# A change to a kernel

A Trainium2 kernel in raw Bass. Each change is traced through the code before it is run; then its result is given, and at the end why.

## The inputs

From the reference program:

~~~python
kernel_name = 'mk_perceiver_d2_seqx_r2_e4c3b0'
~~~

The reference program's inputs, by name, type and shape:

~~~text
x: float32 [1, 512, 512]
ctx_1024: float32 [1, 8192, 512]
mask_BxS2_bk0: bool [1, 8192]
mask_Bx1xSxS2_ik1: int32 [1, 1, 512, 8192]
L0_xattn_Wq: float32 [512, 512]
L0_xattn_bq: float32 [512]
L0_xattn_Wkv: float32 [1024, 512]
L0_xattn_bkv: float32 [1024]
L0_xattn_qn_w: float32 [32]
L0_xattn_qn_b: float32 [32]
L0_xattn_kn_w: float32 [32]
L0_xattn_kn_b: float32 [32]
L0_xattn_Wo: float32 [512, 512]
L0_xattn_bo: float32 [512]
L0_attn_w_qkv: float32 [512, 1536]
L0_attn_b_qkv: float32 [1536]
L0_attn_w_out: float32 [512, 512]
L0_attn_b_out: float32 [512]
L0_ffn_router: float32 [512, 8]
L0_ffn_W1: float32 [8, 512, 2048]
L0_ffn_W2: float32 [8, 2048, 512]
L1_xattn_Wq: float32 [512, 512]
L1_xattn_bq: float32 [512]
L1_xattn_Wk: float32 [512, 512]
L1_xattn_bk: float32 [512]
L1_xattn_Wv: float32 [512, 512]
L1_xattn_bv: float32 [512]
L1_xattn_Wo: float32 [512, 512]
L1_xattn_bo: float32 [512]
L1_attn_cantor_coords: float32 [1024]
L1_attn_Wq: float32 [512, 512]
L1_attn_Wk: float32 [512, 512]
L1_attn_Wv: float32 [512, 512]
L1_attn_Wo: float32 [512, 512]
L1_attn_bo: float32 [512]
L1_ffn_Wg: float32 [512, 8]
L1_ffn_W1: float32 [8, 512, 1024]
L1_ffn_W2: float32 [8, 1024, 512]
~~~

## The kernel

This version passes the check below. Parts that the changes do not touch are left out, as marked.

~~~python
from contextlib import ExitStack
import numpy as np
import concourse.bass as bass
from concourse import mybir
F32 = mybir.dt.float32
BF16 = mybir.dt.bfloat16
I32 = mybir.dt.int32
U8 = mybir.dt.uint8
ALU = mybir.AluOpType
ACT = mybir.ActivationFunctionType
AX = mybir.AxisListType
P = 128
D = 512
T = 512
NQ = T // P
DC = D // P
# ... lines 17 to 72 left out
class Attention:
    def __init__(self, name, wq, wk, wv, wo, bo, fixed=None, count=None, norm=False, row_mask=False,
# ... lines 75 to 78 left out
        self.norm = norm
        self.row_mask = row_mask
# ... lines 81 to 84 left out
        if fixed is not None:
# ... lines 86 to 89 left out
        self.order = list(range(KT_))[::-1] if fixed == 0 else list(range(KT_))
        self.bq, self.bk, self.bv = [f"{name}_b{x}" if name != "L1a" else "zero" for x in "qkv"]
class Chip:
    pass
def blocks_to_do(eng, m, L):
    if L.fixed is not None:
        return 1
    return eng.value_load(m.CTL[0:1, L.count:L.count + 1], min_val=0, max_val=NB)
UNWAITED = []
def wait_alone(eng, sem, value):
    eng.wait_ge(sem, value)
    eng.sem_inc(UNWAITED[0], 1)
def to_raise(m, loops, further={}):
# ... lines 103 to 105 left out
    m.raises += [(sem, 1 + further.get(sem, 0)) for sem in fresh]
    return 1
def raise_all(nc, m):
# ... lines 109 to 111 left out
    for sem, amount in raises:
        nc.gpsimd.sem_inc(sem, amount)
def one(j):
    return slice(j, j + 1) if isinstance(j, int) else bass.ds(j, 1)
def first_iterations(nc, i):
    return nc.s_assert_within(i, 0, NB // 4 - 1, skip_runtime_bounds_check_because="inside If(i < NB // 4)")
def active_loop(eng, n, body, also=None):
    with eng.Fori(0, NB // 4) as group:
        with eng.If(group * 4 < n):
            with eng.Fori(0, 4) as j:
# ... lines 122 to 124 left out
                if also is not None:
                    also(i)
def over_blocks(eng, L, n, body):
    if L.fixed is not None:
# ... lines 129 to 131 left out
def active_blocks(nc, m, tag, count):
# ... lines 133 to 136 left out
    class Parts:
# ... lines 138 to 149 left out
        def vector(dve):
# ... lines 151 to 164 left out
            v.tensor_scalar(LST, m.ramp[0:NB, 1:NB + 1], POS, F, ALU.is_equal, ALU.mult).then_inc(steps_done, 1)
# ... lines 166 to 169 left out
        def tensor(pe):
# ... lines 171 to 176 left out
            t.matmul(m.bank[3][0:1, 1:1 + NB], m.index[0:NB, 0:1], LST, start=True, stop=True).then_inc(products_done, 1)
    return Parts
def unmasked_blocks(nc, m, tag, unmasked, count):
    steps_done, products_done = m.sem(tag + "_dve"), m.sem(tag + "_pe")
    F, POS, LST, RF = m.small[0:NB, 80:81], m.small[0:NB, 82:83], m.small[0:NB, 84:84 + NB], m.small[:, 116:120]
    class Parts:
        listed, listed_at = steps_done, 12
        @staticmethod
        def vector(dve):
# ... lines 186 to 195 left out
            v.tensor_scalar(m.RN[:, :], m.RA[:, :], NEG, None, ALU.mult).then_inc(steps_done, 1)
            v.tensor_scalar(m.RNROW[:, :], m.RAROW[:, :], NEG, None, ALU.mult).then_inc(steps_done, 1)
# ... lines 198 to 202 left out
            v.tensor_scalar(LST, m.ramp[0:NB, 1:NB + 1], POS, F, ALU.is_equal, ALU.mult).then_inc(steps_done, 1)
# ... lines 204 to 207 left out
        def tensor(pe):
# ... lines 209 to 223 left out
            t.matmul(m.bank[3][0:1, 1:1 + NB], m.index[0:NB, 0:1], LST, start=True, stop=True).then_inc(products_done, 1)
    return Parts
def normalised_rows(nc, m, tag):
    steps_done, std_ready, transposed, copied = m.sem(tag + "_ln"), m.sem(tag + "_ln_sqrt"), m.sem(tag + "_ln_tr"), m.sem(tag + "_ln_xnt")
    ST, MV, SD = m.small[:, 0:24], m.small[:, 24:32], m.small[:, 32:36]
    class Parts:
        ready = copied
        @staticmethod
        def vector(dve):
# ... lines 233 to 243 left out
            for t in range(NQ):
                v.tensor_scalar(m.XN[:, t, :], m.X[:, t, :], MV[:, 2 * t:2 * t + 1], SD[:, t:t + 1],
                                ALU.subtract, ALU.mult).then_inc(steps_done, 1)
# ... lines 247 to 269 left out
def normalised_tiles(nc, m, n, turned):
# ... lines 271 to 273 left out
    class Parts:
        ready = copied
        @staticmethod
        def vector(dve, q):
# ... lines 278 to 286 left out
            v.tensor_scalar(m.XN[:, q, :], m.X[:, q, :], MV[:, 2 * q:2 * q + 1], SD[:, q:q + 1],
                            ALU.subtract, ALU.mult).then_inc(steps_done, 1)
# ... lines 289 to 306 left out
def centre(dve, v, W, MW, centred, x):
    Wg = W[:, :, x * P:(x + 1) * P].rearrange("p c (h f) -> p c h f", f=HD)
    mean = MW[:, DC * G * x:DC * G * (x + 1)].rearrange("p (c h) -> p c h", h=G)
    v.tensor_reduce(mean, Wg, AX.X, ALU.add).then_inc(centred, 1)
    dve.wait_ge(centred, 3 * x + 1)
    v.tensor_scalar(mean, mean, 1.0 / HD, None, ALU.mult).then_inc(centred, 1)
    dve.wait_ge(centred, 3 * x + 2)
    v.tensor_tensor(Wg, Wg, mean.unsqueeze(3).to_broadcast([P, DC, G, HD]), ALU.subtract).then_inc(centred, 1)
def rows(g, n=HD):
    return slice(HD * g, HD * g + n)
def row_maxima(nc, m, L):
    n = L.name + "_max"
    dyn, norm = L.fixed is None, L.norm
    N = normalised_rows(nc, m, n) if dyn and not L.keys_begun else None
    U = unmasked_blocks(nc, m, n + "_blocks", m.UNMASKED[:, :, :], L.lists) if L.lists is not None else None
    S = active_blocks(nc, m, n + "_active", L.count) if L.first else None
    keys_centred = m.sem(n + "_wk_centred", norm)
    whole = dyn and not L.row_mask
    counting = norm
    wq_loaded, wv_loaded = m.sem(n + "_wq", norm), m.sem(n + "_wv", not L.keys_begun)
    steps_done, centred = m.sem(n + "_dve"), m.sem(n + "_centred", norm)
    q_projected, q_read = m.sem(n + "_qproj"), m.sem(n + "_qread")
    biases_read, query_ready = (m.sem(n + x, norm) for x in ("_bmean", "_qfull"))
    q_variance, q_root, q_inverse, q_spread, q_scaled = (m.sem(n + x, norm) for x in ("_qvar", "_qroot", "_qrstd", "_qspread", "_qscaled"))
# ... lines 331 to 336 stand in the diff
    v_projected, v_read = m.sem(n + "_vproj"), m.sem(n + "_vread")
    scores_ready, scores_taken, bias_ready = m.sem(n + "_scores"), m.sem(n + "_taken"), m.sem(n + "_bias", dyn)
    squared, inverse_ready, keys_final = m.sem(n + "_sq", norm), m.sem(n + "_rstd", norm), m.sem(n + "_kfull", dyn)
    maxima_done, mask_summed = m.sem(n + "_block", whole), m.sem(n + "_summed", L.row_mask)
    first_context = [m.sem(f"{n}_ctx_first{d}", norm) for d in range(DC)]
    values_stored = [m.sem(f"{n}_vstored{kb}", dyn) for kb in range(KT_)]
    keys_stored = [m.sem(f"{n}_kstored{c}", dyn) for c in range(DC)]
    count_loaded, counted = [m.sem(f"{n}_count_mask{u}", counting) for u in range(4)], m.sem(n + "_counted", counting)
    NS = DC * NQ
    QF = m.QF
    KSRC, VSRC = (m.CT, m.CTV) if dyn else (m.XNT, m.XNT)
    NK = DC + 1 if norm else DC
    values_list = [("v", kb, d) for kb in range(KT_) for d in range(DC)]
    beside, beside_last = ([("k", c, d) for c in range(DC) for d in range(DC)] + values_list), values_list
    if not dyn:
        beside_last = [(x, c, d) for c in range(1, DC) for x in "kq" for d in range(DC)] + values_list
    def after_quad(k, todo, first=0):
        k, n = k - first, NS - first
        return todo[k * len(todo) // n:(k + 1) * len(todo) // n] if k >= 0 else []
    VAR_AFTER, INVERSE_AFTER, SPREAD_AFTER = 8, (9, 10), 11
    order = list(range(NS))
    if norm:
        order.insert(SPREAD_AFTER + 1, "spread")
    NPAIR = 2 * len(order)
    PRE = 2 if norm else 0
    begun = L.keys_begun
# ... lines 363 to 368 stand in the diff
    def first_pair(i):
        return i * NPAIR + PRE + B
    def chunk_scored(i, c):
        return first_pair(i) + 2 * (order.index(c * NQ + NQ - 1) + 1)
    def spread_pair(i):
        return first_pair(i) + 2 * order.index("spread")
    def value_bank(kb):
        return m.bank[7 - kb % 2] if dyn else m.bank[6 + kb % 2]
    def block_of(eng, j):
        at = slice(L.count + 1 + j, L.count + 2 + j) if isinstance(j, int) else bass.ds(j + (L.count + 1), 1)
        return bass.ds(eng.value_load(m.CTL[0:1, at], min_val=0, max_val=NB - 1), 1)
    class Parts:
        @staticmethod
        def sync(sp):
            if S:
                sp.wait_ge(S.listed, S.listed_at)
            nb = blocks_to_do(sp, m, L)
            def load_context(j, t, sem):
                sp.dma_start(t[:, :, :], m.d["ctx"][block_of(sp, j)].rearrange("a p c k -> (a p) c k")).then_inc(sem, 16)
            def load_mask(j):
                b = block_of(sp, j)
                if L.row_mask:
                    sp.dma_start(m.MI[:, :, :], m.d["mask_q"][b].rearrange("a p t k -> (a p) t k")).then_inc(mask_loaded, 16)
                else:
                    sp.dma_start(m.KMW[:, :], m.d["keymask"][b].to_broadcast([P, KB // 4])).then_inc(mask_loaded, 16)
            def keep_keys(j, c):
                wait_alone(sp, keys_final, j * DC + c + 1 + B)
                sp.dma_start(m.KSAVE[one(j), :, c, :].rearrange("a p n -> (a p) n"), m.KF[:, c, :]).then_inc(keys_stored[c], 16)
# ... lines 397 to 399 left out
            if dyn and not begun:
# ... lines 401 to 405 left out
            if dyn and not begun:
                load_mask(0)
            for t, src, sem in ((m.WQ, L.wq, wq_loaded), (m.WV, L.wv, wv_loaded)):
                if not begun and (dyn or t is m.WV):
                    sp.dma_start(t[:, :, :], m.d[src].rearrange("(c p) n -> p c n", p=P)).then_inc(sem, 16)
            if not dyn:
                sp.dma_start(m.MB[:, :, :], m.d["biases"][L.fixed, 0]).then_inc(mask_loaded, 16)
# ... lines 413 to 415 left out
                    sp.wait_ge(m.bias_loaded, 16 * BIAS_PARTS[L.fixed])
                    sp.dma_start(m.XS[:, :], m.d["zeros"].to_broadcast(list(m.XS.shape))).then_inc(slots_cleared, 16)
                    sp.wait_ge(slots_cleared, 16)
                return nb
            sp.wait_ge(k_projected, DC + B)
            with sp.If(nb > 1):
                load_context(1, m.CT, context_loaded)
            if begun:
                with sp.If(nb < 2):
                    load_context(0, m.CT, context_loaded)
            sp.wait_ge(q_projected, DC)
            load_context(0, m.CTV, values_context)
            for c in range(DC):
                keep_keys(0, c)
            def load_counted(i):
                with sp.If(i < NB // 4):
                    i4 = first_iterations(nc, i)
                    wait_alone(sp, counted, i * 4 * NQ + B)
                    for u in range(4):
                        sp.dma_start(m.COUNT[u], m.d["mask_q"][bass.ds(i4 * 4 + u, 1)].rearrange("a p t k -> (a p) t k")).then_inc(count_loaded[u], 16)
            def body(i):
# ... lines 437 to 443 stand in the diff
                        load_context(i + 2, m.CT, context_loaded)
                    keep_values(i, 0)
                    keep_values(i, 1)
                    for c in range(DC - 1):
                        keep_keys(i + 1, c)
                    keep_values(i, 2)
                    keep_values(i, 3)
                    with sp.If(i + 2 < nb):
                        load_context(i + 1, m.CTV, values_context)
                    keep_keys(i + 1, DC - 1)
# ... lines 454 to 459 stand in the diff
            return nb
        @staticmethod
        def tensor(pe):
            if S:
                S.tensor(pe)
            t = nc.tensor
            def project_keys(j, x, d):
                bank = m.bank[6 + x % 2] if dyn else m.bank[6]
                if x == 0 and norm and isinstance(j, int):
                    pe.wait_ge(first_context[d], 16 + B)
                if d == 0:
                    if x == 0 and dyn and not (norm and isinstance(j, int)):
                        pe.wait_ge(context_loaded, j * 16 + 16 + B)
                        if not isinstance(j, int):
                            pe.wait_ge(v_read, (j - 1) * KT_ + B)
                    if dyn:
                        pe.wait_ge(k_read, j * NK + max(0, x - 1) + B)
                    elif x:
                        pe.wait_ge(k_read, x)
                n0 = T // 2 if x == 0 and not dyn else 0
                last = t.matmul(bank[:, n0:], m.WK[:, d, x * P:(x + 1) * P], KSRC[:, d, n0:], start=d == 0, stop=d == DC - 1)
                if d == DC - 1:
                    last.then_inc(k_projected, 1)
            def project_queries(c, d):
# ... lines 484 to 488 left out
                n0 = T // 2 if c == 0 and not dyn else (NQ - 1) * P if c < 2 and begun else 0
# ... lines 490 to 492 left out
            def variances(j):
                pe.wait_ge(k_read, j * NK + DC - 1 + B)
# ... lines 495 to 498 left out
            def project_values(i, kb, d, keys_before, tokens):
                if d == 0:
                    if kb == 0:
                        if tokens is m.CTV and dyn:
                            pe.wait_ge(values_context, i * 16 + 16 + B)
                        if tokens is m.CT:
# ... lines 505 to 507 left out
                        pe.wait_ge(k_read, keys_before * NK - (NK - DC) + B)
                    elif kb == 1:
                        if dyn:
                            pe.wait_ge(k_read, keys_before * NK + B)
# ... lines 512 to 518 left out
            def spread(j, before, at):
                pe.wait_ge(inverse_ready, j * 4 + 4 + B)
                for half in range(2):
                    pe.wait_ge(scores_taken, before + max(0, 2 * at - 2 + half))
                    for e in range(2):
                        c = 2 * half + e
                        last = t.matmul(m.pair[(2 * at + half) % 3][:, e, :], m.head_rows[rows(c), :], m.RSTD[rows(c), :],
                                        start=True, stop=True)
                    last.then_inc(scores_ready, 1)
            def quad(i, at, k):
                c, q = k // NQ, k % NQ
                k0, k1 = L.keys_of[q]
                if q == 0:
                    pe.wait_ge(query_ready if norm else q_read, c + 1)
                    pe.wait_ge(keys_final if dyn else k_read, i * DC + c + 1 + B)
                for half in range(2):
                    pe.wait_ge(scores_taken, first_pair(i) + max(0, 2 * at - 2 + half))
                    for e in range(2):
                        g = 2 * half + e
                        last = t.matmul(m.pair[(2 * at + half) % 3][:, e, k0:k1], QF[rows(g), c, q * P:(q + 1) * P],
                                        m.KF[rows(g), c, k0:k1], start=True, stop=not whole)
                    if not whole:
                        last.then_inc(scores_ready, 1)
                if not whole:
                    return
                if k == 0:
                    pe.wait_ge(bias_ready, i + 1 + B)
                for half in range(2):
                    for e in range(2):
                        g = 2 * half + e
                        last = t.matmul(m.pair[(2 * at + half) % 3][:, e, :], m.PICK[rows(g, 4), :], m.KEYROW[rows(g, 4), :],
                                        start=False, stop=True)
                    last.then_inc(scores_ready, 1)
# ... lines 552 to 554 left out
            def scores(i, ahead):
                for at, k in enumerate(order if ahead else range(NS)):
                    if k == "spread":
                        spread(i + 1, first_pair(i), at)
# ... lines 559 to 608 left out
            if not begun:
# ... lines 610 to 618 left out
            if norm:
                pe.wait_ge(inverse_ready, 4 + B)
                for half in range(2):
                    for e in range(2):
                        c = 2 * half + e
                        last = t.matmul(m.pair[1 + half][:, e, :], m.head_rows[rows(c), :], m.RSTD[rows(c), :], start=True, stop=True)
                    last.then_inc(scores_ready, 1)
                pe.wait_ge(k_read, NK + B)
# ... lines 627 to 630 left out
            else:
                pe.wait_ge(centred, 3 * DC)
                project_queries(3, 0)
                pe.wait_ge(scores_taken, PRE + B)
# ... lines 635 to 639 left out
            if not begun:
# ... lines 641 to 645 left out
            def body(i):
                with pe.If(i + 1 < nb):
                    scores(i, True)
                with pe.If(i + 1 >= nb):
                    if begun:
# ... lines 651 to 656 left out
        def scalar(act, at_last):
# ... lines 658 to 666 left out
            def keys(j, c):
                if dyn:
                    act.wait_ge(keys_final, j * DC + B)
                act.wait_ge(k_projected, j * NK + c + 1 + B)
# ... lines 671 to 674 left out
                a.activation((m.KW if dyn else m.KF)[:, c, :], bank, ACT.Identity, bias=b).then_inc(k_read, 1)
            def key_roots(j):
                act.wait_ge(k_projected, j * NK + DC + 1 + B)
                a.activation(m.RSTD, m.bank[6], ACT.Sqrt, bias=m.EPS[:, :]).then_inc(k_read, 1)
            def finish_keys(j, c, free):
                act.wait_ge(scores_taken, (B if free is None else spread_pair(free)) + c // 2 + 1)
                act.wait_ge(keys_stored[c], j * 16 + B)
                if free is not None:
                    act.wait_ge(scores_ready, chunk_scored(free, c))
                a.activation(m.KF[:, c, :], m.KW[:, c, :], ACT.Identity, bias=m.vec("kn_b")[:, 0:1],
                             scale=m.vec("kn_w")[:, 0:1]).then_inc(keys_final, 1)
# ... lines 686 to 713 left out
                return nb
            if not begun:
                act.wait_ge(steps_done, 6)
                keys(0, 0)
                N.root(act)
                for c in range(1, DC - 1):
                    keys(0, c)
                N.copies(act)
                keys(0, DC - 1)
                key_roots(0)
                squared_query(0)
                squared_query(1)
                query_roots(0)
                finish_keys(0, 0, None)
                finish_keys(0, 1, None)
                finish_keys(0, 2, None)
                squared_query(2)
                finish_keys(0, 3, None)
                finish_query(0)
                finish_query(1)
                squared_query(3)
# ... lines 735 to 743 stand in the diff
                    masked(i)
                def count_one(u):
                    if counting:
                        with act.If(i < NB // 4):
                            count(first_iterations(nc, i), u)
                with act.If(i + 1 < nb):
                    keys(i + 1, 0)
                    keys(i + 1, 1)
                    count_one(0)
                    keys(i + 1, 2)
                    count_one(1)
                    keys(i + 1, 3)
                    if norm:
                        key_roots(i + 1)
                    count_one(2)
                    values(i, 0)
                    values(i, 1)
                    if norm:
                        for c in range(DC - 1):
                            finish_keys(i + 1, c, i)
                    values(i, 2)
# ... lines 765 to 774 left out
            def count_four(i):
                with act.If(i >= nb):
                    with act.If(i < NB // 4):
                        for u in range(4):
                            count(first_iterations(nc, i), u)
            active_loop(act, nb, body, count_four if counting else None)
            return nb
        @staticmethod
        def gpsimd(pool):
            g = nc.gpsimd
            if S:
                pool.wait_ge(q_projected, DC)
            g.memset(m.NMX, 0.0).then_inc(slots_zeroed, 1)
            pool.wait_ge(slots_zeroed, 1)
            g.memset(m.NMX.rearrange("p (a w) -> p a w", w=HD)[:, :, 3:4], 1.0).then_inc(slots_zeroed, 1)
            if not dyn:
                return 1
            if begun:
                pool.wait_ge(scores_taken, 2 + PRE + B)
            for c in range(DC):
                g.memset(m.PSUMS[c], 0.0).then_inc(zeroed, 1)
            g.memset(m.OACC[:, :, :], 0.0).then_inc(zeroed, 1)
# ... lines 797 to 816 stand in the diff
        def vector(dve, at_last):
            if S:
                S.vector(dve)
            nb = blocks_to_do(dve, m, L)
            v = nc.vector
            def invert(j, part):
                dve.wait_ge(k_read, j * NK + DC + 1 + B)
                s = m.RSTD[:, P * part:P * part + P]
                v.reciprocal(s, s).then_inc(inverse_ready, 1)
            def scale(before, at):
                for half in range(2):
# ... lines 828 to 841 stand in the diff
                dve.wait_ge(mask_loaded, i * 16 + 16 + B)
                v.tensor_scalar(m.KEYROW, m.KM[:, 0:KB], m.mask_factor, m.mask_offset, ALU.mult, ALU.add).then_inc(bias_ready, 1)
            def scale_query(c):
                dve.wait_ge(q_spread, c + 1)
# ... lines 846 to 854 stand in the diff
                    dve.wait_ge(bias_ready, i + 1 + B)
                else:
                    dve.wait_ge(mask_loaded, 16)
                for at, k in enumerate(order if ahead else range(NS)):
                    if k == "spread":
                        scale(first_pair(i), at)
                        continue
                    c, q = k // NQ, k % NQ
                    k0, k1 = L.keys_of[q]
                    for half in range(2):
                        h = G * c + 2 * half
                        at_pair = first_pair(i) + 2 * at + half
                        pair = m.pair[(2 * at + half) % 3]
                        if whole:
# ... lines 869 to 874 stand in the diff
                        for e in range(2):
                            mx = m.MX[:, H * q + h + e:H * q + h + e + 1]
                            last = v.tensor_tensor_reduce(m.JUNK[:, 2 * half + e, k0:k1], pair[:, e, k0:k1], bias, 1.0, mx,
                                                          ALU.add, ALU.max, mx)
                        last.then_inc(scores_taken, 1)
                    if norm and k == 0:
                        with dve.If(i < 1):
                            scale_query(2)
                            scale_query(3)
                    if ahead and norm and k in INVERSE_AFTER:
                        for part in range(2):
                            invert(i + 1, 2 * INVERSE_AFTER.index(k) + part)
                if whole:
                    dve.wait_ge(scores_taken, first_pair(i) + 2 * (len(order) if ahead else NS))
                    v.tensor_tensor(m.MX[:, :], m.MX[:, :], m.MXW[:, :], ALU.max).then_inc(maxima_done, 1)
                    wait_alone(dve, maxima_done, i + 1 + B)
            v.memset(m.MX[:, :], LOWEST).then_inc(steps_done, 1)
            if norm:
                v.memset(m.EPS[:, :], 1e-6).then_inc(steps_done, 1)
                dve.wait_ge(S.vectors, 16)
                for b in ("qn_w", "qn_b"):
                    v.tensor_scalar(m.vec(b), m.vec(b), SCALE, None, ALU.mult).then_inc(steps_done, 1)
# ... lines 897 to 899 left out
            elif not dyn:
                v.tensor_scalar(m.vec(L.bq), m.vec(L.bq), SCALE, None, ALU.mult).then_inc(steps_done, 1)
            else:
                v.tensor_scalar(m.RAROWS[:, :], m.RAROW[:, :], SCALE, None, ALU.mult).then_inc(steps_done, 1)
            if not dyn:
# ... lines 905 to 908 left out
                dve.wait_ge(scores_taken, 2 * NS)
                return nb
            if not begun:
# ... lines 912 to 919 left out
                N.vector_copies(dve)
            if norm:
                for part in range(4):
                    invert(0, part)
                def invert_query(first):
                    dve.wait_ge(q_root, first + 2 + first // 2 + 1)
                    s = m.RSTDQ[HD * first:HD * (first + 2), :]
                    v.reciprocal(s, s).then_inc(q_inverse, 1)
                for half in range(2):
                    dve.wait_ge(scores_ready, B + half + 1)
                    s = m.KW[:, 2 * half:2 * half + 2, :]
                    v.tensor_tensor(s, s, m.pair[1 + half], ALU.mult).then_inc(scores_taken, 1)
                invert_query(0)
                scale_query(0)
                scale_query(1)
                key_bias(0)
                invert_query(2)
            else:
                dve.wait_ge(steps_done, 2)
                for c in range(DC):
                    dve.wait_ge(q_projected, c + 1)
# ... lines 941 to 947 stand in the diff
                    return
                with dve.If(i + 1 < nb):
                    maxima(i, True)
# ... lines 951 to 956 stand in the diff
            return nb
    A = Chip()
    A.parts = Parts
    A.slots_zeroed, A.zeroed, A.context_loaded = slots_zeroed, zeroed, context_loaded
    A.v_projected, A.v_read, A.mask_summed, A.bias_ready = v_projected, v_read, mask_summed, bias_ready
    A.B, A.slots_cleared = B, slots_cleared
    A.first_loads = S.first_loads if S else None
    return A
def shifts(nc, m, L, A):
    n = L.name
    steps_done, transposed, summed, flags_written = (
        m.sem(n + x, used) for x, used in (("_shift_dve", True), ("_shift_tr", True), ("_shift_sums", L.row_mask), ("_shift_flags", L.row_mask)))
    even_written, odd_written = m.sem(n + "_shift_even"), m.sem(n + "_shift_odd")
    R = m.small[:, 0:64]
    parts = m.NMX.rearrange("p (a w) -> p a w", w=HD)
    class Parts:
        flags, flags_at = flags_written, 3
        @staticmethod
        def ready(pe, c):
            pe.wait_ge(odd_written if c % 2 else even_written, c // 2 + 1)
        @staticmethod
        def vector(dve):
            v = nc.vector
            dve.wait_ge(A.slots_zeroed, 2)
            v.tensor_scalar(parts[:, :, 0], m.MX[:, :], -1.0, None, ALU.mult).then_inc(steps_done, 1)
            dve.wait_ge(steps_done, 1)
            v.scalar_tensor_tensor(R, m.MX[:, :], -1.0, parts[:, :, 0], ALU.mult, ALU.subtract).then_inc(steps_done, 1)
# ... lines 984 to 1008 left out
        def tensor(pe, values_read, masks_summed):
            t = nc.tensor
            if L.row_mask:
                pe.wait_ge(steps_done, 1)
                pe.wait_ge(A.mask_summed, masks_summed)
                t.matmul(m.bank[0][0:1, 0:NQ * NB], m.ones[:, 0:1], m.SUMS[:, :, :], start=True, stop=True).then_inc(summed, 1)
            pe.wait_ge(steps_done, 4)
            pe.wait_ge(A.v_read, values_read)
# ... lines 1017 to 1022 left out
def project_out(nc, m, L, router_loaded, weights_loaded):
# ... lines 1024 to 1032 left out
    class Parts:
# ... lines 1034 to 1039 left out
        def tensor(pe, sum_taken, sums, added_up, additions):
# ... lines 1041 to 1048 left out
            for half in HALVES:
                pe.wait_ge(inverted, 1 + (half is HALVES[1]))
                for c in range(DC):
                    for g in range(G):
                        last = t.matmul(m.bank[SPREAD[c]][rows(g), half], m.chunk_rows[rows(g), rows(c)], INV[rows(g), half],
# ... lines 1054 to 1060 left out
            def logits(q):
                if router_loaded is None:
# ... lines 1063 to 1069 left out
            if router_loaded is not None:
# ... lines 1071 to 1086 left out
            if weights_loaded is not None:
# ... lines 1088 to 1091 left out
            if weights_loaded is not None:
# ... lines 1093 to 1113 left out
        def vector(dve):
            v = nc.vector
            dve.wait_ge(denominators, 1)
            for half in HALVES:
                v.reciprocal(INV[:, half], m.bank[0][:, half]).then_inc(inverted, 1)
            for c in range(DC):
                dve.wait_ge(spread, DC + c + 1)
                v.tensor_tensor(m.OACC[:, c, :], m.OACC[:, c, :], m.bank[SPREAD[c]], ALU.mult).then_inc(normalised, 1)
# ... lines 1122 to 1127 left out
            if router_loaded is not None:
                dve.wait_ge(logits_done, NQ)
    return Parts
def weighted_values(nc, m, L, weights, A):
    M = shifts(nc, m, L, A)
# ... lines 1133 to 1135 left out
    dyn = L.fixed is None
    mask_loaded, bias_ready, sum_zeroed = m.sem(n + "_mask", dyn), m.sem(n + "_bias", dyn), m.sem(n + "_zeroed", L.fixed == 1)
    scores_ready, exp_ready, product_done, sum_taken, added_up = (m.sem(n + x) for x in ("_scores", "_exp", "_product", "_psum", "_acc"))
    keys_loaded = [m.sem(f"{n}_keys{c}", dyn) for c in range(DC)]
    steps = [(c, k) for c in range(DC) for k in range(KT_)]
    NS = len(steps)
    kt = L.order
    whole = dyn and not L.row_mask
    NROW = 4 if whole else 3
    B = to_raise(m, dyn, {product_done: NP - 1, sum_taken: NP - 1, added_up: 1})
    BP, BA = (B + NP - 1, B + 1) if dyn else (0, 0)
    O = project_out(nc, m, L, *((None, next_loaded) if dyn else (next_loaded, None)))
    def tile_free(i, s):
        return i * NS + s - NP + 1 + BP if dyn else max(0, s - NP + 1)
    class Parts:
        @staticmethod
        def sync(sp, nb):
            def load_mask(at):
                b = sp.value_load(m.CTL[0:1, bass.ds(at + L.count, 1)], min_val=0, max_val=NB - 1)
                if L.row_mask:
                    sp.dma_start(m.MI[:, :, :], m.d["mask_k"][bass.ds(b, 1)].rearrange("a p t k -> (a p) t k")).then_inc(mask_loaded, 16)
                else:
                    sp.dma_start(m.KMW[:, :], m.d["keymask"][bass.ds(b, 1)].to_broadcast([P, KB // 4])).then_inc(mask_loaded, 16)
            def load_keys(block, c):
                sp.dma_start(m.KF[:, c, :], m.KSAVE[one(block), :, c, :].rearrange("a p n -> (a p) n")).then_inc(keys_loaded[c], 16)
                sp.dma_start(m.V[:, :, c * P:(c + 1) * P],
# ... lines 1162 to 1168 stand in the diff
                if L.row_mask:
                    sp.wait_ge(product_done, KT_ + BP)
            else:
                sp.wait_ge(A.v_projected, KT_)
            O.load_output_weights(sp)
            for to, src in weights:
                sp.dma_start(to[:, :, :], m.d[src].rearrange("(c p) n -> p c n", p=P)).then_inc(next_loaded, 16)
            if L.fixed == 0:
                sp.dma_start(m.YS[:, :], m.d["zeros"].to_broadcast(list(m.YS.shape))).then_inc(slots_cleared, 16)
                sp.wait_ge(slots_cleared, 16)
            if not dyn:
                sp.wait_ge(next_loaded, 16 * len(weights))
                return
            def body(i):
                with sp.If(i + 1 < nb):
                    wait_alone(sp, bias_ready, i * KT_ + KT_ + B)
                    load_mask(i + 1)
                    for c in range(DC):
                        wait_alone(sp, product_done, i * NS + (c + 1) * KT_ + BP)
                        load_keys(i, c)
            active_loop(sp, nb, body)
            sp.wait_ge(next_loaded, 16 * len(weights))
        @staticmethod
        def tensor(pe, nb):
# ... lines 1193 to 1207 left out
            def scores(i, s, flag):
                c, k = steps[s]
                q0, q1 = L.queries_of[kt[k]]
                if c == 0 and dyn:
                    pe.wait_ge(bias_ready, i * KT_ + k + 1 + B)
# ... lines 1213 to 1230 left out
                for g in range(G):
                    if not biases and g % 2 == 0:
                        pe.wait_ge(exp_ready, i * (2 * NS) + max(0, 2 * s - 2 + g // 2) + B)
                    t.matmul(out(g), m.KF[rows(g), c, ks], m.QF[rows(g), c, q0:q1], start=not biases, stop=False)
                if L.row_mask:
# ... lines 1236 to 1239 left out
                for g in range(G):
                    last = t.matmul(out(g), stationary[rows(g, NROW), :], m.SHIFT[rows(g, NROW), c, q0:q1], start=False, stop=True)
                    if g % 2:
                        last.then_inc(scores_ready, 1)
            def masked(i):
                if not L.row_mask:
                    return None
                return pe.value_load(m.CTL[0:1, slice(C_M, C_M + 1) if isinstance(i, int) else bass.ds(i + C_M, 1)], min_val=0, max_val=1)
# ... lines 1248 to 1256 left out
            M.tensor(pe, nb * KT_ + A.B, nb * NQ + A.B)
            if not dyn:
                pe.wait_ge(m.bias_loaded, 16 * BIAS_PARTS[L.fixed])
            if L.row_mask:
# ... lines 1261 to 1274 left out
        def scalar(act, nb):
            a = nc.scalar
            def exponentials(i, s):
# ... lines 1278 to 1281 left out
                for half in range(2):
                    act.wait_ge(scores_ready, (i * NS + s) * 2 + half + 1 + B)
                    a.activation(m.PE_[:, s % NP, 2 * half:2 * half + 2, q0:q1], m.pair[(2 * s + half) % 3][:, :, q0:q1],
# ... lines 1285 to 1295 left out
        def vector(dve, nb):
            v = nc.vector
            def bias(i, kb):
                dve.wait_ge(mask_loaded, i * 16 + 16 * L.row_mask + B)
                if L.row_mask:
                    v.scalar_tensor_tensor(m.MBK[:, kb, :], m.MI[:, kb, :], 1.0, m.RNROW[:, :],
                                           ALU.is_equal, ALU.mult).then_inc(bias_ready, 1)
                else:
                    ks = slice(kb * P, (kb + 1) * P)
                    v.tensor_scalar(m.KEYROW[:, ks], m.KM[:, ks], m.mask_factor, m.mask_offset,
                                    ALU.mult, ALU.add).then_inc(bias_ready, 1)
# ... lines 1307 to 1336 left out
            if L.row_mask:
                M.vector_flags(dve, nb)
            M.vector_copies(dve)
            if dyn:
                for kb in range(1, KT_):
                    bias(0, kb)
                dve.wait_ge(A.zeroed, DC + 1)
# ... lines 1344 to 1349 left out
def attention(nc, m, L, weights, then=None):
    A = row_maxima(nc, m, L)
    W = weighted_values(nc, m, L, weights, A)
    counts_free = m.sem(L.name + "_left", then is not None)
# ... lines 1354 to 1356 left out
    first, second, third = A.parts, W.parts, then(A, W) if then else None
    if A.first_loads:
        A.first_loads(nc.sync)
    raise_all(nc, m)
    if third:
        nc.gpsimd.sem_inc(counts_free, 1)
# ... lines 1363 to 1392 left out
def mixture(nc, m, tag, w1, w2, F, RS, probs, relu2, A, W, following=None, result=None):
# ... lines 1394 to 1406 left out
    unstored = 16 if result is not None else 0
    B = to_raise(m, True, {output_stored: unstored})
# ... lines 1409 to 1435 left out
    XE = m.KF[:, :, :].rearrange("p c n -> p (c n)")[:, 0:DC * RS].rearrange("p (c n) -> p c n", n=RS)
# ... lines 1437 to 1448 left out
    class Parts:
        @staticmethod
        def vector(dve):
# ... lines 1452 to 1458 left out
            if probs:
# ... lines 1460 to 1465 left out
                do(v.tensor_tensor(r3(LG), r3(LG), bc(AA), ALU.mult))
# ... lines 1467 to 1469 left out
            v.tensor_tensor(TIED, rivals[:, :, :, 0:E - 1], own[:, :, :, 0:E - 1], ALU.is_equal).then_inc(steps_done, 1)
            do(v.tensor_tensor(ABOVE, rivals, own, ALU.is_gt))
            do(v.tensor_tensor(TIED, TIED, earlier, ALU.mult))
# ... lines 1473 to 1478 left out
            for k in range(2):
                do(v.tensor_tensor(T2, LG, ONE[k], ALU.mult))
# ... lines 1481 to 1484 left out
            def one_hot(e, q):
                do(v.tensor_scalar(HOT[:, e, q, :], m.wide_ramp[:, 0:RS], RK[:, E * q + e:E * q + e + 1],
                                   SM[:, E * q + e:E * q + e + 1], ALU.is_equal, ALU.mult))
# ... lines 1488 to 1507 left out
            do(v.tensor_scalar(T1[:, 0:E], m.bank[3][:, E:2 * E], float(RS), float(RS * (E - 1)), ALU.mult, ALU.add))
# ... lines 1509 to 1517 left out
            do(v.scalar_tensor_tensor(r3(RK), ramp8, float(RS), r3(RK), ALU.mult, ALU.add))
            do(v.scalar_tensor_tensor(T1[:, 0:E], m.ramp[:, 0:E], -float(RS), T1[:, 0:E], ALU.mult, ALU.add))
            do(v.tensor_tensor(r3(T2), r3(T2), T1[:, 0:E].unsqueeze(1).to_broadcast([P, NQ, E]), ALU.mult))
            do(v.tensor_tensor(RK, RK, T2, ALU.add))
            for k in range(2):
                do(v.tensor_tensor(T2, RK, ONE[k], ALU.mult))
# ... lines 1524 to 1526 left out
            if probs:
# ... lines 1528 to 1530 left out
                do(v.tensor_tensor(GW[:, :, 0], MM[0], BB, ALU.mult))
                do(v.tensor_tensor(GW[:, :, 1], MM[1], BB, ALU.mult))
            else:
# ... lines 1534 to 1537 left out
                do(v.tensor_tensor(GW[:, :, 1], AA, BB, ALU.mult))
            def shares_of_last():
                do(v.tensor_scalar(LB, LB, float(RS), float(RS * (E - 1)), ALU.mult, ALU.add))
                do(v.tensor_scalar(REL, m.GS[:, :], LB, None, ALU.subtract))
                for q in range(NQ):
                    j = 2 * q
                    do(v.tensor_scalar(SHARE[:, q * P:(q + 1) * P], m.ramp[:, :], REL[:, j:j + 1], m.GW[:, j:j + 1],
                                       ALU.is_equal, ALU.mult))
                    do(v.tensor_scalar(SHARE1, m.ramp[:, :], REL[:, j + 1:j + 2], m.GW[:, j + 1:j + 2],
                                       ALU.is_equal, ALU.mult))
                    do(v.tensor_tensor(SHARE[:, q * P:(q + 1) * P], SHARE[:, q * P:(q + 1) * P], SHARE1, ALU.add))
                do(v.scalar_tensor_tensor(m.GW[:, :], REL, 0.0, m.GW[:, :], ALU.is_lt, ALU.mult))
                m.mark["shared"] = m.steps
            def add_gathered(q):
                for k in range(2):
# ... lines 1553 to 1556 left out
                    v.scalar_tensor_tensor(m.X[:, q, :], GY[:, j, :], m.GW[:, j:j + 1], m.X[:, q, :],
                                           ALU.mult, ALU.add).then_inc(x_added, 1)
            nr = dve.value_load(m.CTL[0:1, C_NR:C_NR + 1], min_val=0, max_val=NR)
            with dve.Fori(0, NR) as i:
                with dve.If(i < nr):
                    for k in range(NF):
                        out = HS[:, 4 * k:4 * k + 4, :].rearrange("p (a b) n -> p a (b n)", a=2)
                        ex = EX[:, k % 2]
                        if relu2:
# ... lines 1566 to 1568 left out
                            v.tensor_tensor(out, ex, ex, ALU.mult).then_inc(hidden_copied, 1)
                        else:
                            dve.wait_ge(activated, i * NF + k + 1 + B)
                            v.tensor_tensor(out, ex, hidden[k % 2], ALU.mult).then_inc(hidden_copied, 1)
# ... lines 1573 to 1575 left out
                    if result is not None:
# ... lines 1577 to 1589 left out
            if result is not None:
# ... lines 1591 to 1595 left out
        def sync(sp):
# ... lines 1597 to 1605 left out
            if following:
                b = bass.ds(sp.value_load(m.CTL[0:1, following.count + 1:following.count + 2], min_val=0, max_val=NB - 1), 1)
                sp.dma_start(KSRC[:, :, :], m.d["ctx"][b].rearrange("a p c k -> (a p) c k")).then_inc(next_loaded, 16)
                for t, src in ((m.WK, following.wk), (m.WQ, following.wq), (m.WV, following.wv)):
                    if t is m.WV:
# ... lines 1611 to 1624 left out
            if following:
                b = bass.ds(sp.value_load(m.CTL[0:1, following.count + 1:following.count + 2], min_val=0, max_val=NB - 1), 1)
                sp.wait_ge(next_keys, DC)
                sp.dma_start(m.MI[:, :, :], m.d["mask_q"][b].rearrange("a p t k -> (a p) t k")).then_inc(next_loaded, 16)
                sp.wait_ge(next_loaded, 80)
            if result is not None:
# ... lines 1631 to 1635 left out
        def gpsimd(pool):
            pool.wait_ge(steps_done, m.mark["slots"])
            if W.cleared:
                pool.wait_ge(A.slots_cleared, 16)
# ... lines 1640 to 1656 left out
        def scalar(act):
# ... lines 1658 to 1668 left out
            with act.Fori(0, NR) as i:
                with act.If(i < nr):
# ... lines 1671 to 1682 left out
                    if result is not None:
# ... lines 1684 to 1692 left out
                    if result is None:
# ... lines 1694 to 1700 left out
            if following:
                act.wait_ge(tokens_copied, nr + B)
                for c in range(DC):
                    act.wait_ge(next_keys, c + 1)
                    nc.scalar.activation(m.KF[:, c, :], m.bank[NEXT[c]], ACT.Identity,
# ... lines 1706 to 1716 left out
        def tensor(pe):
# ... lines 1718 to 1755 left out
            with pe.Fori(0, NR) as i:
                with pe.If(i < nr):
# ... lines 1758 to 1770 left out
                    with pe.If(i >= 1):
                        with pe.If(i + 1 < nr):
                            transposes(i + 1)
                        if result is not None:
# ... lines 1775 to 1794 left out
                    if result is not None:
# ... lines 1796 to 1827 left out
def build(nc, d, out):
    with ExitStack() as ctx:
# ... lines 1830 to 1835 left out
        def sem(name, used=True):
            if not used:
                return None
            m.open_sems.append(nc.alloc_semaphore(name=name))
            m.fresh.append(m.open_sems[-1])
            return m.open_sems[-1]
        def layer_done():
            m.left_sems, m.open_sems = m.open_sems, []
        m.sem = sem
# ... lines 1845 to 1847 left out
        m.KF, m.CT, m.V = sb("KF", [P, DC, KB]), sb("CT", [P, DC, KB]), sb("V", [P, KT_, D])
# ... lines 1849 to 1853 left out
        m.KW, m.SQ = (big(k).rearrange("p (c n) -> p c n", c=DC) for k in (0, 1))
# ... lines 1855 to 1865 left out
        m.MI, m.MB = m.MASK[:, 0].bitcast(I32), m.MASK[:, 1]
# ... lines 1867 to 1877 left out
        m.RA, m.RN, m.WR = sb("RA", [P, NQ]), sb("RN", [P, NQ]), sb("WR", [P, DC, E])
# ... lines 1879 to 1884 left out
        m.ident, m.gmean, m.before, m.upto, m.ones, m.ramp, m.rows, m.chunk_cols, m.head_cols, m.head_rows, m.chunk_rows = (
            tiles[k] for k in CONST)
        at = CONST.index("ramp")
        m.wide_ramp = m.CON[:, at:at + 2, :].rearrange("p k n -> p (k n)")[:, 0:P + HD]
        m.fold, m.index, m.pick = m.rows[:, HD:2 * HD], m.rows[:, 2 * HD:2 * HD + 1], m.rows[:, 2 * HD + 1:2 * HD + 2]
        m.earlier = m.rows[:, 2 * HD + 4:2 * HD + 4 + E * (E - 1)]
        m.mask_factor, m.mask_offset = m.rows[:, 2 * HD + 2:2 * HD + 3], m.rows[:, 2 * HD + 3:2 * HD + 4]
        m.vec = lambda name: m.VT[:, VEC.index(name), :]
# ... lines 1893 to 1898 left out
        UNWAITED[:] = [nc.alloc_semaphore(name="unwaited")]
# ... lines 1900 to 1902 left out
        L1x = Attention("L1x", "L1x_wq", "L1x_wk", "L1x_wv", "L1x_wo", 2, count=C_N1, row_mask=True, keys_begun=True)
        def first_mixture(A, W):
            return mixture(nc, m, "L0f", "L0f_w1", "L0f_w2", 2048, P + HD, False, False, A, W, following=L1x)
# ... lines 1906 to 1910 left out
        def second_mixture(A, W):
            return mixture(nc, m, "L1f", "L1f_w1", "L1f_w2", 1024, P, True, True, A, W, result=out)
# ... lines 1913 to 1961 left out
~~~

## The check

Each version is built for the chip and then run in the instruction-level simulator with its race detector on. The run must end, and the outputs must be finite and agree with the reference within bounds. A version can fail by a data race, a semaphore race, a deadlock, NaN or inf, wrong values, a read of memory that it has not written, or a refusal by the build. The simulator fills memory that was never written with NaN and refuses most reads of bytes that still belong to an earlier tile.

## Change 1, to the kernel above

~~~diff
--- before.py
+++ after.py
@@ -331,6 +331,7 @@
     zeroed, slots_cleared, slots_zeroed = m.sem(n + "_zeroed", dyn), m.sem(n + "_slots", L.fixed == 0), m.sem(n + "_parts_zero")
     if not dyn:
         m.bias_loaded = m.sem(n + "_parts")
+    first_bias = m.sem(n + "_first_bias", L.row_mask)
     m.fresh = []
     context_loaded, values_context = m.sem(n + "_ctx", dyn), m.sem(n + "_ctxv", dyn)
     mask_loaded, k_projected, k_read = m.sem(n + "_mask"), m.sem(n + "_kproj"), m.sem(n + "_kread")
@@ -363,6 +364,8 @@
     further = {sem: 16 for sem in values_stored}
     if norm:
         further[context_loaded] = 16
+    if L.row_mask:
+        further[bias_ready] = NQ
     if begun:
         further.update({mask_loaded: 16, context_loaded: 16, k_projected: DC, k_read: DC, keys_final: DC})
     B = to_raise(m, dyn, further)
@@ -437,7 +440,7 @@
                 if counting:
                     load_counted(i)
                 with sp.If(i + 1 < nb):
-                    wait_alone(sp, bias_ready, i + 1 + B)
+                    wait_alone(sp, bias_ready, (i + 1) * (NQ if L.row_mask else 1) + B)
                     load_mask(i + 1)
                     wait_alone(sp, k_projected, i * NK + NK + DC + B)
                     with sp.If(i + 2 < nb):
@@ -454,6 +457,8 @@
             def count_rest(i):
                 with sp.If(i >= nb):
                     load_counted(i)
+            if L.row_mask:
+                sp.wait_ge(first_bias, NQ)
             active_loop(sp, nb, body, count_rest if counting else None)
             for sem in values_stored + keys_stored:
                 wait_alone(sp, sem, nb * 16 + B)
@@ -735,9 +740,11 @@
                 query_roots(2)
                 finish_query(2)
                 finish_query(3)
+            if L.row_mask:
+                act.wait_ge(first_bias, NQ)
             def masked(i):
-                act.wait_ge(bias_ready, i + 1 + B)
                 for q in range(NQ):
+                    act.wait_ge(bias_ready, i * NQ + q + 1 + B)
                     a.activation(m.SQ[:, q, :], m.MB[:, q, :], ACT.Copy, accum_out=m.SUMS[:, q, one(i)]).then_inc(mask_summed, 1)
             def body(i):
                 if L.row_mask:
@@ -797,20 +804,30 @@
             if S:
                 pool.wait_ge(S.listed, S.listed_at)
             nb = blocks_to_do(pool, m, L)
-            def copy_keys(j, free):
+            def copy_keys(j, free, c):
+                pool.wait_ge(k_read, j * NK + c + 1 + B)
+                pool.wait_ge(keys_stored[c], j * 16 + B)
+                if free is not None:
+                    pool.wait_ge(scores_ready, chunk_scored(free, c))
+                pool.sem_inc(UNWAITED[0], 1)
+                g.tensor_copy(m.KF[:, c, :], m.KW[:, c, :]).then_inc(keys_final, 1)
+            def row_bias(j, free, q):
+                if q == 0:
+                    pool.wait_ge(mask_loaded, j * 16 + 16 + B)
+                pool.wait_ge(mask_summed, free * NQ + q + 1 + B)
+                wait_alone(pool, scores_taken, first_pair(free) + 2 * (order.index((DC - 1) * NQ + q) + 1))
+                g.tensor_scalar(m.MB[:, q, :], m.MI[:, q, :], 1.0, m.RN[:, q:q + 1], ALU.is_equal, ALU.mult).then_inc(bias_ready, 1)
+            if not norm and not begun:
                 for c in range(DC):
-                    pool.wait_ge(k_read, j * NK + c + 1 + B)
-                    pool.wait_ge(keys_stored[c], j * 16 + B)
-                    if free is not None:
-                        pool.wait_ge(scores_ready, chunk_scored(free, c))
-                    pool.sem_inc(UNWAITED[0], 1)
-                    g.tensor_copy(m.KF[:, c, :], m.KW[:, c, :]).then_inc(keys_final, 1)
-            if not norm and not begun:
-                copy_keys(0, None)
+                    copy_keys(0, None, c)
             if not norm:
                 def body(i):
                     with pool.If(i + 1 < nb):
-                        copy_keys(i + 1, i)
+                        for c in range(DC - 1):
+                            copy_keys(i + 1, i, c)
+                        for q in range(NQ if L.row_mask else 0):
+                            row_bias(i + 1, i, q)
+                        copy_keys(i + 1, i, DC - 1)
                 active_loop(pool, nb, body)
             return nb
         @staticmethod
@@ -828,14 +845,10 @@
                     dve.wait_ge(scores_ready, before + 2 * at + half + 1)
                     s = m.KW[:, 2 * half:2 * half + 2, :]
                     v.tensor_tensor(s, s, m.pair[(2 * at + half) % 3], ALU.mult).then_inc(scores_taken, 1)
-            def row_bias(i):
-                if not isinstance(i, int):
-                    dve.wait_ge(scores_taken, first_pair(i))
-                    dve.wait_ge(mask_summed, i * NQ + B)
-                dve.wait_ge(mask_loaded, i * 16 + 16 + B)
+            def first_row_bias():
+                dve.wait_ge(mask_loaded, 16 + B)
                 for q in range(NQ):
-                    last = v.tensor_scalar(m.MB[:, q, :], m.MI[:, q, :], 1.0, m.RN[:, q:q + 1], ALU.is_equal, ALU.mult)
-                last.then_inc(bias_ready, 1)
+                    v.tensor_scalar(m.MB[:, q, :], m.MI[:, q, :], 1.0, m.RN[:, q:q + 1], ALU.is_equal, ALU.mult).then_inc(first_bias, 1)
             def key_bias(i):
                 if not isinstance(i, int):
                     dve.wait_ge(scores_taken, first_pair(i))
@@ -846,9 +859,7 @@
                 v.tensor_tensor(QF[:, c, :], QF[:, c, :], m.bank[2 + c], ALU.mult).then_inc(q_scaled, 1)
             def maxima(i, ahead):
                 if L.row_mask:
-                    with dve.If(i >= 1):
-                        row_bias(i)
-                    dve.wait_ge(bias_ready, i + 1 + B)
+                    pass
                 elif dyn:
                     with dve.If(i >= 1):
                         key_bias(i)
@@ -869,6 +880,8 @@
                             dve.wait_ge(scores_ready, at_pair + 1)
                             v.tensor_reduce(m.MXW[:, H * q + h:H * q + h + 2], pair, AX.X, ALU.max).then_inc(scores_taken, 1)
                             continue
+                        if L.row_mask and c == 0 and half == 0:
+                            dve.wait_ge(bias_ready, i * NQ + q + 1 + B)
                         dve.wait_ge(scores_taken, first_pair(i) + max(0, 2 * at + half - 1))
                         wait_alone(dve, scores_ready, at_pair + 1)
                         bias = m.MB[:, q, k0:k1]
@@ -941,7 +954,7 @@
                     v.scalar_tensor_tensor(QF[:, c, :], m.bank[c % 2], m.vec(L.bq)[:, c:c + 1],
                                            m.RAROWS[:, :], ALU.add, ALU.mult).then_inc(q_read, 1)
                     if c == 1:
-                        row_bias(0)
+                        first_row_bias()
             def body(i):
                 if not norm:
                     maxima(i, True)
@@ -951,6 +964,8 @@
                 with dve.If(i + 1 >= nb):
                     maxima(i, False)
                     at_last(dve)
+            if L.row_mask:
+                dve.wait_ge(first_bias, NQ)
             active_loop(dve, nb, body)
             if not whole:
                 wait_alone(dve, scores_taken, first_pair(nb))
@@ -1162,7 +1177,7 @@
                              m.VSAVE[one(block), :, :, c * P:(c + 1) * P].rearrange("a p k n -> (a p) k n")).then_inc(keys_loaded[c], 16)
             if dyn:
                 if L.row_mask:
-                    wait_alone(sp, A.bias_ready, nb + A.B)
+                    wait_alone(sp, A.bias_ready, nb * NQ + A.B)
                     load_mask(nb)
                 wait_alone(sp, A.context_loaded, nb * 16 + A.B)
                 wait_alone(sp, A.v_projected, nb * KT_ + A.B)
~~~

### Trace

1. Hunks in order.
 - `first_bias` is allocated before `m.fresh = []`, only where `L.row_mask`.
 - `further[bias_ready] = NQ` changes the starting value of `bias_ready`.
 - sync `body` waits for `(i + 1) * NQ + B` before `load_mask(i + 1)`, which writes MI.
 - sync waits for `first_bias` 4 before its loop.
 - scalar waits for `first_bias` 4, and `masked` waits per q on `bias_ready`, reading MB and writing SQ and SUMS.
 - gpsimd: `copy_keys` takes a single c; new `row_bias` reads MI and RN and writes MB[:, q].
 - vector: `row_bias` becomes `first_row_bias`; the per-iteration bias goes away; a `bias_ready` wait appears at c == 0, half == 0; `first_bias` is waited before the loop.
 - `weighted_values` waits for `nb * NQ + A.B`.

2. Which layers? The printed row-mask layer is L1x: dynamic, `keys_begun=True`, no norm. So PRE = 0, NPAIR = 32, NK = DC = 4, and `order` is 0..15. Layers without a row mask get `first_bias` as None, no extra raise, and multiplier 1 in sync. For them only the loop form of `copy_keys` differs, with the same c order.

3. Starting values. `to_raise` returns 1 and raises each fresh semaphore by 1 + further. `bias_ready` starts at 1 + 4 = 5. `first_bias` was allocated before the reset of `m.fresh`, so it stays at 0. Four increments in `first_row_bias` bring it to exactly 4, and the waits ask NQ = 4. These agree.

4. Block 0: does a `bias_ready` wait let a reader through too early? scalar asks q+2 = 2..5, all met by the raise alone. Its reads of MB come after `act.wait_ge(first_bias, NQ)`, though. The vector loop likewise follows `dve.wait_ge(first_bias, NQ)`, which also covers the same-engine write then read. Closed by those two lines.

5. Block 1. Pool in trip i = 0 runs `row_bias(1, 0, q)`, moving `bias_ready` 5→6, 7, 8, 9. scalar and vector at i = 1 ask 4+q+1+1 = 6..9. Trip i = 2 asks 10..13, and pool's trip 1 gives 10..13. Last block nb-1: the final value is 5 + 4(nb-1) = 4nb+1, which equals `nb * NQ + A.B`. With nb = 1 that is 5, already raised, and sync has passed `first_bias` by then.

6. MI reuse. sync body(0) waits for 5, met by the raise; could `load_mask(1)` overwrite MI while vector still reads mask 0? `sp.wait_ge(first_bias, NQ)` stands before the loop and all four reads have incremented it. body(1) waits for 9, the completion of all four pool reads of mask 1. The final load waits for 4nb+1. MI is safe.

7. Mask arrival. `mask_loaded` starts at 1+16 = 17, and `first_row_bias` waits 16+B = 17. The load for block 1 gives 33; pool asks 1*16+16+1 = 33 at q == 0. The next is 49 on both sides. Only one load is in flight, since each next load follows the bias of the previous one.

8. MB reuse. Pool overwrites MB[:, q] for block i+1. Scalar reader: `mask_summed` for block 0, q = 0 goes 1→2, and pool waits 0*4+0+1+1 = 2; q = 3 waits 5. Vector reader: the last read of row q in block i is at k = 12+q. Pool waits 1 + 32i + 2*(13+q): 27 for q = 0, i = 0, and 33 for q = 3. Quad `at` = 12 ends after 26 increments over B, so 27 is both of its halves. Each half increments on the second of two in-order vector instructions, so both reads are over. The vector's own first write of MB precedes its reads through `first_bias`, so write against write is ordered too.

9. RN. Pool now reads `m.RN`, written on vector in `unmasked_blocks` (its calling layer is in left-out lines). Pool's read comes after `scores_taken` increments made by the vector queue in this layer, which are far later than the RN write and its `steps_done` increments. Ordered.

10. Can it stall? Pool trip i: `copy_keys` c = 0..2 needs `k_read` for i+1, stored keys and scored chunks 0..2. For i ≥ 1, all that the scores of block i need from pool is keys i, finished in trip i-1, and MB of block i, also from trip i-1. Then `row_bias` needs the mask, loaded at the start of sync's body(i) on a value reached in trip i-1. It needs `mask_summed` from `masked(i)`, at the head of scalar's body, whose own wait is on trip i-1. It needs `scores_taken` up to pair 32 of block i, which depends on nothing later in pool's trip. Then `copy_keys` c = 3. sync's `keep_keys(i + 1, DC - 1)` comes last in its body, after the mask load. No cycle.

11. Stall at the start. scalar, vector and sync all wait for `first_bias`; it is made at c == 1 of the query loop, which needs `q_projected` 2 and mask 17. sync has already waited for `q_projected` DC, and scalar has nothing printed here that the query projection needs. PE lines in 610 to 645 are partly left out, but `q_read` comes from vector before its new wait. Closed as far as printed.

12. Semaphore sources. `bias_ready` is now raised and incremented by the same gpsimd queue, in rising order; before, vector did the increments. `first_bias` has vector alone. `mask_summed` has scalar alone after the raise. No wait can be met by competing increments.

13. Legality. The pool `tensor_scalar` has MI (int32), RN as a [P, 1] scalar and MB (fp32). All are SBUF, so the Trainium skill's rule that GpSimd has no PSUM access is kept. Each row is its own partition's, so the stale-read warning between Q7 cores does not arise: no pool instruction reads what another core wrote. The skill does not list `tensor_scalar` with `is_equal` on this engine, a small doubt. One semaphore more against the 256 on the core, of which some are reserved, cannot be summed from the printed lines.

14. Weighing: every count matches at first, middle and last trips. The riskiest new access is pool's overwrite of MB[:, q] beside vector's reads, closed by the `wait_alone` on `scores_taken`, with `mask_summed` for scalar. The forecast is a pass, with a remaining doubt over builder acceptance and left-out lines.

Verdict before the run: it passes the check (chance of passing: 83 in 100).

### Result

The version passed the check. It also gave the right result on a Trainium2 chip.

## Why change 1 passed

A near version failed with a semaphore race:

~~~text
SemaphoreRace: Activation (I-8253) waits for semaphore $169 L1x_max_first_bias >= 4, which can be met by Pool (I-5844) (incremented it to 1), DVE (I-5886) (incremented it to 2), DVE (I-5887) (incremented it to 3), DVE (I-5888) (incremented it to 4) and also by DVE (I-5886) (incremented it to 2), DVE (I-5887) (incremented it to 3), DVE (I-5888) (incremented it to 4), DVE (I-5889) (incremented it to 5): on hardware the wait may pass after either.
~~~

From that version to this one:

~~~diff
--- before.py
+++ after.py
@@ -332,4 +332,5 @@
     if not dyn:
         m.bias_loaded = m.sem(n + "_parts")
+    first_bias = m.sem(n + "_first_bias", L.row_mask)
     m.fresh = []
     context_loaded, values_context = m.sem(n + "_ctx", dyn), m.sem(n + "_ctxv", dyn)
@@ -338,5 +339,4 @@
     scores_ready, scores_taken, bias_ready = m.sem(n + "_scores"), m.sem(n + "_taken"), m.sem(n + "_bias", dyn)
     squared, inverse_ready, keys_final = m.sem(n + "_sq", norm), m.sem(n + "_rstd", norm), m.sem(n + "_kfull", dyn)
-    first_bias = m.sem(n + "_first_bias", L.row_mask)
     maxima_done, mask_summed = m.sem(n + "_block", whole), m.sem(n + "_summed", L.row_mask)
     first_context = [m.sem(f"{n}_ctx_first{d}", norm) for d in range(DC)]
@@ -458,4 +458,6 @@
                 with sp.If(i >= nb):
                     load_counted(i)
+            if L.row_mask:
+                sp.wait_ge(first_bias, NQ)
             active_loop(sp, nb, body, count_rest if counting else None)
             for sem in values_stored + keys_stored:
~~~

The weak place is the starting value of `first_bias`. `to_raise` contains `m.raises += [(sem, 1 + further.get(sem, 0)) for sem in fresh]`, so semaphores collected in `m.fresh` are raised from Pool. This version allocates `first_bias` before `m.fresh = []`, which drops it from that list. It stays at 0, and the four increments in `first_row_bias` make exactly the 4 that `wait_ge(first_bias, NQ)` asks.

The near version allocated it after the reset. Its message shows the effect: Pool (I-5844) raised it to 1, so DVE I-5886 to I-5888 already reached 4 and I-5889 made 5. The Activation wait for 4 could pass before the fourth row of MB was written. The rule behind the message: an increment that a wait does not count, but that can stand in for one that it counts, must be ordered after the wait or after the increments that the wait counts. The code fixes which semaphores are raised.

Later blocks hold by exact counts. `bias_ready` starts at 5 and Pool adds four per block. Pool rewrites `m.MB[:, q, :]` only after `mask_summed` (scalar's read) and `scores_taken` at 27 to 33 for the first trip (vector's reads). The added sync wait keeps `load_mask(1)`, whose own wait for 5 the raise already meets, off MI until vector has read it; what happens with only that wait removed is not run.

The trace in hindsight. The forecast was right. Step 3 decided it: `first_bias` is outside the raised list, starts at 0 and ends at 4, the very point on which the near version failed. Steps 4, 6 and 8 close MB and MI. Recounted, the 2 to 5, 9, 17, 33, 27 and 33 all agree.

Step 9 rested on left-out callers for RN, step 11 on left-out PE lines, and step 13 guessed MB's dtype, whose allocation is not printed. The passing run settles the simulator-side doubts: the builder accepts the Pool `tensor_scalar` with `is_equal`, the semaphore count fits, and the start does not stall. The right result on the chip is separate evidence that this version runs there.

To carry over. When a semaphore is added to a kernel that pre-raises a collected list of them, check on which side of the list's reset it is allocated, and recount every absolute wait from the resulting start value.
